# A change to a kernel

A Trainium2 kernel in raw Bass. Each change is traced through the code before it is run; then its result is given, and at the end why.

## The inputs

From the reference program:

~~~python
kernel_name = 'mk_seq_preln_d1_jaxref_r8_d2fe36'
~~~

The reference program's inputs, by name, type and shape:

~~~text
L0_attn_x: float32 [32, 256, 128]
L0_attn_norm_weight: float32 [128]
L0_attn_w_qkv: float32 [3072, 128]
L0_attn_w_out: float32 [128, 1024]
L0_attn_persist_mem: float32 [16, 4, 64]
L0_ffn_wf: float32 [128, 128]
L0_ffn_uf: float32 [128, 128]
L0_ffn_bf: float32 [128]
L0_ffn_wi: float32 [128, 128]
L0_ffn_ui: float32 [128, 128]
L0_ffn_bi: float32 [128]
L0_ffn_wc: float32 [128, 128]
L0_ffn_uc: float32 [128, 128]
L0_ffn_bc: float32 [128]
L0_ffn_wo: float32 [128, 128]
L0_ffn_uo: float32 [128, 128]
L0_ffn_bo: float32 [128]
L0_ffn_in_c: float32 [128]
~~~

## The kernel

This version passes the check below. Parts that the changes do not touch are left out, as marked.

~~~python
import concourse.bass as bass
from concourse import mybir
from contextlib import ExitStack
NB, NT, D = 32, 256, 128
NH, DH, NPM = 16, 64, 4
DI = NH * DH
P = 128
NPAIR = NH // 2
QT = NT // P
NKEY = NT + NPM
NEND = NKEY - 2 * P
Q1 = P - NPM
QE = NT - NEND
SCOL = NT + (NT - Q1)
CHUNKS = [(0, 0, 0), (1, Q1, NT)]
SW0 = P + NPM
WS = 64.0
RS = 256.0
LOWEST = -3e38
EPS_LN = 1e-5
EPS_RMS = 1.1920928955078125e-07
GATES = 3
CONSTS_F32 = [("ident", P), ("cos", 2 * NT), ("sin", 2 * NT), ("ones_sum", 4 * 32), ("ones_end", 2 * P),
              ("sel_shift_end", NH * NEND)]
CONSTS_CAST = [("sel_shift", NH), ("ident", P), ("mask_q", SW0 + NKEY), ("mask_end", NH * NEND),
               ("sel_pair", NPAIR * P)]
def const_slices(consts):
    at, out = 0, {}
    for name, n in consts:
        out[name] = (at, at + n)
        at += n
    return out, at
def wait(eng, sem, count):
    if isinstance(count, int) and count <= 0:
        return
    eng.wait_ge(sem, count)
def build(nc, x, x_last, w_qkv_t, w_out_t, norm_w, pm_k, pm_v, ffn_w, ffn_b, bo_row, consts_f32, consts_cast,
          out):
    f32, f16, bf16 = mybir.dt.float32, mybir.dt.float16, mybir.dt.bfloat16
    ALU = mybir.AluOpType
    ACT = mybir.ActivationFunctionType
    AX = mybir.AxisListType
    C32, _ = const_slices(CONSTS_F32)
    CS, NCONST = const_slices(CONSTS_CAST)
    ctx = ExitStack()
    with ctx:
        def sb(name, shape, dt):
            return ctx.enter_context(nc.sbuf_tensor(name, shape, dt))
        def sem(name):
            return ctx.enter_context(nc.semaphore(name))
# ... lines 51 to 66 left out
        cos = sb("cos", [P, 2 * NT], f32)
        sin = sb("sin", [P, 2 * NT], f32)
        ident_f = sb("ident_f", [P, P], f32)
        ident_b = sb("ident_b", [P, P], bf16)
        mask_q = sb("mask_q", [P, SW0 + NKEY], bf16)
        mask_end = sb("mask_end", [P, NH * NEND], bf16)
        sel_pair = sb("sel_pair", [P, NPAIR, P], f16)
        ones_sum = sb("ones_sum", [P, 4, 32], f32)
        ones_end = sb("ones_end", [P, 2, P], f32)
        bias_raw = sb("bias_raw", [P, 4], f32)
        bias_half = sb("bias_half", [P, 2], f32)
        nw = sb("nw", [P, 1], f32)
        bo_sb = sb("bo_sb", [1, D], f32)
        bo_one = sb("bo_one", [1, P], f32)
        pmk_raw = sb("pmk_raw", [P, NPAIR * NPM], f32)
        sh = sb("sh", [P, QT + 1, 6], f32)
        sh_mv = sb("sh_mv", [P, QT + 1, 2], f32)
        sh_u = sb("sh_u", [P, QT + 1], f32)
        sh_r = sb("sh_r", [P, QT + 1], f32)
        expo = sb("expo", [P, QT + 1], f32)
        gate_col = sb("gate_col", [P, NPAIR], f32)
        eps = sb("eps", [P, QT + 1], f32)
        one_e2 = sb("one_e2", [P, QT + 1], f32)
        e1_e2 = sb("e1_e2", [P, QT + 1], f32)
        carry = sb("carry", [P, NH + 3], f32)
        xn0 = sb("xn0", [P, (QT + 1) * D], f32)
        rope_a = sb("rope_a", [P, 4, 2 * NT], f32)
        rope_b = sb("rope_b", [P, 2, 2 * NT], f32)
        qk = sb("qk", [P, NH, 2 * NKEY], f32)
        k_end = sb("k_end", [P, 2, NPAIR * NEND], f32)
        qk_h = sb("qk_h", [P, NPAIR, 2 * NKEY], f16)
        v_sb = sb("v_sb", [P, 2, DI], f32)
        v_end = sb("v_end", [NPAIR * NEND, DI], f32)
        top = sb("top", [P, 2, QT, 2, 64], f32)
        masked = sb("masked", [P, 2, SW0 + NKEY], bf16)
        prob = sb("prob", [P, 4, 2, SCOL], f32)
        prob_add = sb("prob_add", [P, 4, 2, NT - Q1], f32)
        prob_end = sb("prob_end", [NPAIR * NEND, 2, NPAIR, NEND], f32)
        prob_end_sum = sb("prob_end_sum", [NPAIR * NEND, 2, NEND], f32)
        raw = sb("raw", [P, NPAIR, NT], f32)
        linv = sb("linv", [P, NT], f32)
        linv_hi = sb("linv_hi", [P, NT], f16)
        linv_lo = sb("linv_lo", [P, NT], f16)
        sx = sb("sx", [P, QT, 6], f32)
        sx_mv = sb("sx_mv", [P, QT, 2], f32)
        sx_b = sb("sx_b", [P, QT], f32)
        sx_r = sb("sx_r", [P, QT], f32)
        xn = sb("xn", [P, QT * D], f32)
        xt_hi = sb("xt_hi", [P, NT], f16)
        xt_lo = sb("xt_lo", [P, NT], f16)
        th = sb("th", [P, GATES, NT], f32)
        ga = sb("ga", [P, NT], f32)
        gb = sb("gb", [P, NT], f32)
        c2 = sb("c2", [P, NT], f32)
        c_hi = sb("c_hi", [P, NT], f16)
        c_lo = sb("c_lo", [P, NT], f16)
        cf = sb("cf", [P, QT * D], f32)
        v_end_dram = nc.dram_tensor("v_end_scratch", [P, DI], f32, kind="Internal").ap()
        bank = [ctx.enter_context(nc.psum_tensor(f"bank{i}", [P, 512], f32)) for i in range(8)]
        ps_proj = [bank[0], bank[1]]
        ps_st = [bank[2], bank[3]]
        ps_sm = bank[4]
        ps_pv = bank[5]
        ps_sum = bank[6]
        ps_misc = bank[7]
        S = {n: sem(n) for n in (
            "ld_x0 ld_x1 ld_x2 ld_x3 ld_w ld_wv ld_c ld_ident ld_rope ld_ffn ld_small ld_wo v_pm ld_end "
            "casts_act casts_dve casts_pool end_xn end_tr end_hi end_done ve_ready ve_copied ve_stored "
            "h_stats h_rstd h_xn h_tr h_hi_done h_lo_done "
            "qk_proj qk_read rope_mul rope_sum hi_done qk_done sm_ready max_done top_done top_tr top_copied "
            "st_ready exp_done causal_done prob_added pv_ready raw_done sum_ready linv_done r_ready norm_done y_ready x1_done "
            "v_ready v_done v_end sx_done sx_rstd xn_ready xt_ready xt_hi_done xt_lo_done gate_ready gate_read state_done "
            "end_exp end_summed k_end_done cf_ready cf_done fin_sum fin_sum_pool fin_tanh fin_out fin_out_pool stored "
            "dve_pro dve_s dve_h dve_b dve_c pool_h pool_b").split()}
        DVE_H, DVE_B, DVE_C, POOL_H = 1, 2, 1, 2
        SHUF = [i ^ 1 for i in range(32)]
        FIN, FIN_DVE_ADD, FIN_DVE_RES = 8, 6, 5
        FIN_ORDER = (0, 1, 6, 2, 3, 7, 4, 5)
        XCH = (0, 1, 4, NB // 2, NB)
        ld_x = [S[f"ld_x{i}"] for i in range(4)]
        x_d = x.rearrange("b (q p) d -> p b q d", p=P)
        out_d = out.rearrange("b (q p) d -> p b q d", p=P)
        def at3(t, b):
            return t[:, b, :] if isinstance(b, int) else t[:, bass.ds(b, 1), :].rearrange("p o n -> p (o n)")
        def at3s(t, b, lo, hi):
            return t[:, b, lo:hi] if isinstance(b, int) else t[:, bass.ds(b, 1), lo:hi].rearrange("p o n -> p (o n)")
        def iterations(eng, body):
            for j in (0, 1, 2):
                body(j, True, True, j >= 1, j >= 2)
            with eng.Fori(3, NB - 1) as j:
                body(j, True, True, True, True)
            body(NB - 1, False, True, True, True)
            body(NB, False, False, True, True)
            body(NB + 1, False, False, False, True)
        OWN = (slice(0, 64), slice(64, 128))
        def fin_add(eng, g):
            v = pre[:, 4 * g:4 * g + 4, :]
            return eng.tensor_tensor(v, v, cf[:, :].unsqueeze(1).to_broadcast([P, 4, QT * D]), ALU.add)
        def fin_res(eng, g):
            o = x_sb[:, 4 * g:4 * g + 4, :]
            return eng.tensor_tensor(o, o, pre[:, 4 * g:4 * g + 4, :], ALU.add)
        def top_bank(j, h):
            return ps_st[1] if h % 2 and (h > 12 or isinstance(j, int) and j == 0) else ps_sm
        block = ctx.enter_context(nc.Block())
        @block.sync
        def _(sp):
            def const_f32(t, name):
                return sp.dma_start(t, consts_f32[:, C32[name][0]:C32[name][1]])
            def load_x(i):
                lo, hi = XCH[i], XCH[i + 1]
                sp.dma_start(x_sb[:, lo:hi, :].rearrange("p b (q d) -> p b q d", q=QT),
                             x_d[:, lo:hi, :, :]).then_inc(ld_x[i], 16)
            sp.dma_start(x_end[:, :], x_last).then_inc(S["ld_end"], 16)
            load_x(0)
            const_f32(ident_f[:, :], "ident").then_inc(S["ld_ident"], 16)
            sp.dma_start(nw[:, :], norm_w).then_inc(S["ld_ident"], 16)
            sp.dma_start(bias_raw[:, :], ffn_b).then_inc(S["ld_ident"], 16)
            const_f32(cos[:, :], "cos").then_inc(S["ld_rope"], 16)
            const_f32(sin[:, :], "sin").then_inc(S["ld_rope"], 16)
            sp.dma_start(c_raw, consts_cast).then_inc(S["ld_c"], 16)
            sp.dma_start(pmk_raw[:, :], pm_k).then_inc(S["ld_small"], 16)
            sp.dma_start(bo_sb[:, :], bo_row).then_inc(S["ld_small"], 16)
            const_f32(ones_sum[:, :, :].rearrange("p c n -> p (c n)"), "ones_sum").then_inc(S["ld_small"], 16)
            const_f32(ones_end[:, :, :].rearrange("p e n -> p (e n)"), "ones_end").then_inc(S["ld_small"], 16)
            const_f32(k_end[:, :, :].rearrange("p e n -> p (e n)"), "sel_shift_end").then_inc(S["ld_small"], 16)
            load_x(1)
            sp.dma_start(f_raw, ffn_w).then_inc(S["ld_ffn"], 16)
            sp.dma_start(wo_sb[:, :, :], w_out_t.rearrange("(c p) d -> p c d", p=P)).then_inc(S["ld_wo"], 16)
            load_x(2)
            load_x(3)
            sp.wait_ge(S["ve_copied"], 2)
            sp.dma_start(v_end_dram, raw[:, 0:4, :].rearrange("p c n -> p (c n)")).then_inc(S["ve_stored"], 16)
            sp.wait_ge(S["ve_stored"], 16)
            def body(j, h, a, b, c):
                if not a:
                    return
                wait(sp, S["pv_ready"], NPAIR * j)
                src = v_end_dram[NEND * j:NEND * j + NEND, :] if isinstance(j, int) else v_end_dram[bass.ds(j * NEND, NEND), :]
                for s in range(NPAIR):
                    sp.dma_start(v_end[s * NEND:(s + 1) * NEND, :], src).then_inc(S["v_end"], 16)
                sp.wait_ge(S["v_done"], 4 * j + 2)
                sp.dma_start(v_sb[0:NPM, 0, :], pm_v).then_inc(S["v_pm"], 16)
            iterations(nc.sync, body)
            for g in (0, 1, 2, 6, 3, 7, 4, 5):
                if g < FIN_DVE_RES:
                    sp.wait_ge(S["fin_out"], g + 1)
                else:
                    sp.wait_ge(S["fin_out_pool"], (6, 7, 5).index(g) + 1)
                sp.dma_start(out_d[:, 4 * g:4 * g + 4, :, :],
                             x_sb[:, 4 * g:4 * g + 4, :].rearrange("p b (q d) -> p b q d", q=QT)).then_inc(S["stored"], 16)
            sp.wait_ge(S["stored"], 16 * FIN)
        @block.gpsimd
        def _(pool):
            G = nc.gpsimd
            G.memset(expo[:, :], -0.5).then_inc(S["casts_pool"], 1)
            G.memset(top[:, :, :, :, :], 0.0).then_inc(S["casts_pool"], 1)
            G.memset(h_hi[:, 0:NPM], 0.0).then_inc(S["casts_pool"], 1)
            G.memset(h_lo[:, 0:NPM], 0.0).then_inc(S["casts_pool"], 1)
            G.memset(bo_one[:, :], WS).then_inc(S["casts_pool"], 1)
            G.memset(eps[:, :], EPS_LN).then_inc(S["casts_pool"], 1)
            G.memset(one_e2[:, :], 1.0 + EPS_RMS).then_inc(S["casts_pool"], 1)
            G.memset(e1_e2[:, :], EPS_LN * EPS_RMS).then_inc(S["casts_pool"], 1)
            def factors(n, count, base):
                v, u = sh_mv[:, 0:n, 1], sh_u[:, 0:n]
                pool.wait_ge(S["h_stats"], count)
                G.tensor_tensor(u, v, one_e2[:, 0:n], ALU.mult).then_inc(S["pool_h"], 1)
                pool.wait_ge(S["pool_h"], base + 1)
                G.tensor_tensor(u, u, e1_e2[:, 0:n], ALU.add).then_inc(S["pool_h"], 1)
                pool.wait_ge(S["pool_h"], base + 2)
                G.tensor_tensor(sh_r[:, 0:n], u, expo[:, 0:n], ALU.pow).then_inc(S["h_rstd"], 1)
            pool.wait_ge(S["casts_pool"], 8)
            factors(QT + 1, 1, 0)
            pool.wait_ge(S["ld_rope"], 32)
            def causal(bj, s):
                pool.wait_ge(S["exp_done"], NH * bj + 2 * s + 2)
                G.tensor_tensor(gate_col[:, s:s + 1], expo[:, 0:1], expo[:, 0:1], ALU.mult)
                c0 = prob[:, s % 4, :, 0:P]
                c1 = prob[:, s % 4, :, NT:NT + P]
                G.affine_select(out=c0, in_=c0, compare_op=ALU.is_ge, fill=0.0, base=NPM,
                                pattern=[[0, 2], [1, P]], channel_multiplier=-1)
                G.affine_select(out=c1, in_=c1, compare_op=ALU.is_ge, fill=0.0, base=0,
                                pattern=[[0, 2], [1, P]], channel_multiplier=-1).then_inc(S["causal_done"], 1)
            def body(j, h, a, b, c):
                bj, cj = j - 1, j - 2
                for s in range(NPAIR):
                    if a:
                        pool.wait_ge(S["qk_read"], NPAIR * j + s + 1)
                        G.tensor_tensor(rope_b[:, s % 2, :], rope_b[:, s % 2, :], sin[:, :], ALU.mult).then_inc(S["rope_mul"], 1)
                    if b:
                        causal(bj, s)
                    if a:
                        pool.wait_ge(S["rope_mul"], NPAIR * j + s + 1)
                        G.tensor_tensor(rope_a[:, s % 4, :], rope_a[:, s % 4, :], rope_b[:, s % 2, :],
                                        ALU.add).then_inc(S["rope_sum"], 1)
                    if h and s == 3:
                        factors(QT, j + 2, POOL_H * (j + 1))
                    if c and s == 2:
                        pool.wait_ge(S["sx_done"], cj + 1)
                        G.tensor_tensor(sx_b[:, :], sx_mv[:, :, 1], eps[:, 0:QT], ALU.add).then_inc(S["pool_b"], 1)
                        pool.wait_ge(S["pool_b"], cj + 1)
                        G.tensor_tensor(sx_r[:, :], sx_b[:, :], expo[:, 0:QT], ALU.pow).then_inc(S["sx_rstd"], 1)
            iterations(nc.gpsimd, body)
            pool.wait_ge(S["cf_done"], 1)
            for g in range(FIN_DVE_ADD, FIN):
                fin_add(G, g).then_inc(S["fin_sum_pool"], 1)
            pool.wait_ge(S["x1_done"], NB)
            for g in (6, 7, 5):
                pool.wait_ge(S["fin_tanh"], FIN_ORDER.index(g) + 1)
                fin_res(G, g).then_inc(S["fin_out_pool"], 1)
        @block.scalar
        def _(act):
            A = nc.scalar
            act.dma_start(w_raw[:, 0:2 * DI], w_qkv_t[:, 0:2 * DI]).then_inc(S["ld_w"], 16)
            act.dma_start(w_raw[:, 2 * DI:3 * DI], w_qkv_t[:, 2 * DI:3 * DI]).then_inc(S["ld_wv"], 16)
            def cast(ins):
                ins.then_inc(S["casts_act"], 1)
            act.wait_ge(S["ld_ident"], 48)
            cast(A.activation(bias_half[:, :], bias_raw[:, 0:2], ACT.Copy, scale=0.5))
            act.wait_ge(S["ld_w"], 16)
            cast(A.activation(w_hi[:, 0:2 * DI], w_raw[:, 0:2 * DI], ACT.Copy, scale=WS))
            def h_high(count, read=0):
                act.wait_ge(S["h_tr"], count)
                wait(act, S["v_ready"], read)
                A.activation(h_hi[:, NPM:NKEY], ps_st[0][:, 0:NT], ACT.Copy, scale=nw[:, :]).then_inc(S["h_hi_done"], 1)
            h_high(1)
            act.wait_ge(S["end_tr"], 1)
            A.activation(h_end[:, 0, :], ps_sum[:, 0:P], ACT.Copy, scale=nw[:, :]).then_inc(S["end_hi"], 1)
            act.wait_ge(S["ld_wv"], 16)
            cast(A.activation(w_hi[:, 2 * DI:3 * DI], w_raw[:, 2 * DI:3 * DI], ACT.Copy, scale=WS))
            act.wait_ge(S["ld_c"], 16)
            def const(name):
                return c_raw[:, CS[name][0]:CS[name][1]]
            cast(A.copy(qk[:, :, NT:NT + NKEY], const("sel_shift").unsqueeze(2).to_broadcast([P, NH, NKEY])))
            cast(A.copy(ident_b[:, :], const("ident")))
            cast(A.copy(mask_q[:, :], const("mask_q")))
            act.wait_ge(S["ld_small"], 80)
            act.wait_ge(S["casts_act"], 4)
            pk = pmk_raw[:, :].rearrange("p (c n) -> p c n", c=NPAIR)
# ... lines 305 to 307 left out
            def late_casts():
                cast(A.copy(mask_end[:, :], const("mask_end")))
                cast(A.copy(sel_pair[:, :, :].rearrange("p c n -> p (c n)"), const("sel_pair")))
                act.wait_ge(S["ld_ffn"], 16)
                fr = f_raw.rearrange("p (g n) -> p g n", g=8)
                cast(A.activation(f_hi[:, 0:4, :], fr[:, 0:4, :], ACT.Copy, scale=WS))
                cast(A.activation(f_hi[:, 4:8, :], fr[:, 4:8, :], ACT.Copy, scale=WS / 2))
            def end_values():
                for u in range(2):
                    act.wait_ge(S["ve_ready"], u + 1)
                    A.activation(raw[:, 2 * u:2 * u + 2, :].rearrange("p c n -> p (c n)"), bank[6 + u][:, :], ACT.Copy,
                                 scale=1.0 / WS).then_inc(S["ve_copied"], 1)
            def hi(j, s):
                act.wait_ge(S["rope_sum"], NPAIR * j + s + 1)
                wait(act, S["sm_ready"], NH * (j - 1) + 2 * s + 2)
                A.activation(qk_h[:, s, :].rearrange("p (u n) -> p u n", u=2)[:, :, 0:NT],
                             rope_a[:, s % 4, :].rearrange("p (u n) -> p u n", u=2), ACT.Copy).then_inc(S["hi_done"], 1)
            def full(j, s):
                wait(act, S["st_ready"], NH * (j - 1) + 2 * s + 2)
                if isinstance(j, int) and j == 0 and s == 0:
                    act.wait_ge(S["casts_act"], 9)
                for e in range(2):
                    h, own = 2 * s + e, OWN[e]
                    ins = A.activation(qk[own, h, 0:2 * (NT + NPM)].rearrange("p (u n) -> p u n", u=2)[:, :, 0:NT],
                                       rope_a[own, s % 4, :].rearrange("p (u n) -> p u n", u=2), ACT.Copy)
                ins.then_inc(S["qk_done"], 1)
            def exp(bj, h):
                s = h // 2
                act.wait_ge(S["st_ready"], NH * bj + h + 1)
                if h % 2 == 0:
                    wait(act, S["sum_ready"], 4 * bj + (s - 4) // 2 + 1)
                if h == 2:
                    wait(act, S["pv_ready"], NPAIR * bj)
                    wait(act, S["end_summed"], bj)
                    A.activation(prob_end[:, :, :, :].rearrange("p e s q -> p (e s q)"),
                                 ps_st[0][0:NPAIR * NEND, SCOL:SCOL + NH * NEND], ACT.Exp).then_inc(S["end_exp"], 1)
                A.activation(prob[:, s % 4, h % 2, :], ps_st[h % 2][:, 0:SCOL], ACT.Exp).then_inc(S["exp_done"], 1)
            def spread_top(j, half, parities):
                act.wait_ge(S["top_tr"], 2 * j + half + 1)
                wait(act, S["st_ready"], NH * (j - 1) + NH // 2 * (half + 1))
                o = (ps_misc, ps_sm)[half]
                for e in parities:
                    h0, h1 = NH // 2 * half + e, NH // 2 * (half + 1)
                    ins = A.activation(qk[OWN[1 - e], h0:h1:2, 0:NT],
                                       o[OWN[1 - e], 0:NT].unsqueeze(1).to_broadcast([64, NPAIR // 2, NT]), ACT.Copy)
                if parities[-1] == 1:
                    ins.then_inc(S["top_copied"], 1)
            def raw_copy(bj, s):
                act.wait_ge(S["pv_ready"], NPAIR * bj + s + 1)
                if s == 0:
                    wait(act, S["y_ready"], bj)
                if isinstance(bj, int) and bj == 0 and s == 0:
                    act.wait_ge(S["ve_stored"], 16)
                A.activation(raw[:, s, :], ps_pv[:, 0:NT], ACT.Copy, scale=1.0 / RS).then_inc(S["raw_done"], 1)
            def body(j, h, a, b, c):
                bj, cj = j - 1, j - 2
                for s in range(NPAIR):
                    if a and s == 7:
                        hi(j, s - 1)
                    if b:
                        exp(bj, 2 * s)
                        exp(bj, 2 * s + 1)
                    if c and s == 4:
                        act.wait_ge(S["xt_ready"], cj + 1)
                        wait(act, S["gate_ready"], 2 * cj)
                        A.activation(xt_hi[:, :], ps_misc[:, 0:NT], ACT.Copy).then_inc(S["xt_hi_done"], 1)
                    if a and 1 <= s < 7:
                        hi(j, s - 1)
                    if a and s >= 1:
                        full(j, s - 1)
                    if isinstance(j, int) and j == 0 and s == 4:
                        end_values()
                        late_casts()
                    if c and s == 5:
                        act.wait_ge(S["gate_ready"], 2 * cj + 1)
                        wait(act, S["state_done"], cj)
                        A.activation(th[:, 0, :], ps_misc[:, 0:NT], ACT.Tanh, bias=bias_half[:, 0:1],
                                     scale=0.5 / WS)
                        A.activation(th[:, 1, :], ps_misc[:, NT:2 * NT], ACT.Tanh, bias=bias_half[:, 1:2],
                                     scale=0.5 / WS).then_inc(S["gate_read"], 1)
                        act.wait_ge(S["gate_ready"], 2 * cj + 2)
                        A.activation(th[:, 2, :], ps_proj[0][:, 0:NT], ACT.Tanh, bias=bias_raw[:, 2:3],
                                     scale=1.0 / WS)
                        A.activation(at3(pre, cj), ps_proj[0][:, NT:2 * NT], ACT.Copy).then_inc(S["gate_read"], 1)
                    if b and s >= 1:
                        raw_copy(bj, s - 1)
                    if a and s >= 6:
                        spread_top(j, 0, (s - 6,))
                if a:
                    def value_copy(n):
                        act.wait_ge(S["v_ready"], 4 * j + n + 1)
                        if n == 0:
                            wait(act, S["pv_ready"], NPAIR * j)
                        A.activation(v_sb[:, n // 2, (n % 2) * 512:(n % 2) * 512 + 512], ps_proj[n % 2][:, :], ACT.Copy,
                                     scale=1.0 / WS).then_inc(S["v_done"], 1)
                    hi(j, NPAIR - 1)
                    value_copy(0)
                if b:
                    raw_copy(bj, NPAIR - 1)
                if a:
                    for n in range(1, 4):
                        value_copy(n)
                if h:
                    h_high(j + 2, 4 * j + 4)
                if a:
                    full(j, NPAIR - 1)
                    act.wait_ge(S["qk_done"], NPAIR * j + NPAIR)
                    wait(act, S["st_ready"], NH * (j - 1) + 3)
                    for e in range(2):
                        ins = A.activation(k_end[OWN[e], e, :].rearrange("p (s n) -> p s n", s=NPAIR),
                                           qk[OWN[e], e::2, NKEY + QE:NKEY + NT], ACT.Copy)
                    ins.then_inc(S["k_end_done"], 1)
                    spread_top(j, 1, (0, 1))
# ... lines 421 to 434 left out
        def _(dve):
            V = nc.vector
            chain = [0]
            def link(ins):
                chain[0] += 1
                ins.then_inc(S["dve_pro"], 1)
                dve.wait_ge(S["dve_pro"], chain[0])
            def moments(src, mv, n):
                for q in range(n):
                    last = V.bn_aggr(mv[:, q, :], src[:, q, :])
                return last
            def normalise(q, src):
                return V.tensor_scalar(xn0[:, q * D:(q + 1) * D], src, sh_mv[:, q, 0:1], sh_r[:, q:q + 1],
                                       ALU.subtract, ALU.mult)
            def h_low(count):
                dve.wait_ge(S["h_hi_done"], count)
                V.scalar_tensor_tensor(h_lo[:, NPM:NKEY], ps_st[0][:, 0:NT], nw[:, :], h_hi[:, NPM:NKEY],
                                       ALU.mult, ALU.subtract).then_inc(S["h_lo_done"], 1)
            dve.wait_ge(S["ld_end"], 16)
            V.bn_stats(sh[:, QT, :], x_end[:, :])
            dve.wait_ge(ld_x[0], 16)
# ... lines 456 to 465 left out
            V.scalar_tensor_tensor(w_lo[:, 0:2 * DI], w_raw[:, 0:2 * DI], WS, w_hi[:, 0:2 * DI], ALU.mult,
                                   ALU.subtract).then_inc(S["casts_dve"], 1)
            dve.wait_ge(S["ld_rope"], 32)
            def end_low():
                dve.wait_ge(S["end_hi"], 1)
                V.scalar_tensor_tensor(h_end[:, 1, :], ps_sum[:, 0:P], nw[:, :], h_end[:, 0, :],
                                       ALU.mult, ALU.subtract).then_inc(S["end_done"], 1)
                dve.wait_ge(S["casts_act"], 3)
                V.scalar_tensor_tensor(w_lo[:, 2 * DI:3 * DI], w_raw[:, 2 * DI:3 * DI], WS, w_hi[:, 2 * DI:3 * DI],
                                       ALU.mult, ALU.subtract).then_inc(S["casts_dve"], 1)
            def scan_starts():
                dve.wait_ge(S["casts_act"], 13)
                fr = f_raw.rearrange("p (g n) -> p g n", g=8)
                for u, scale in ((0, WS), (4, WS / 2)):
                    V.scalar_tensor_tensor(f_lo[:, u:u + 4, :], fr[:, u:u + 4, :], scale, f_hi[:, u:u + 4, :], ALU.mult,
                                           ALU.subtract).then_inc(S["casts_dve"], 1)
                link(V.memset(c2[:, :], 2.0))
                link(V.tensor_scalar(c2[:, :], c2[:, :], bias_raw[:, 3:4], None, ALU.mult))
                link(V.tensor_copy(c_hi[:, :], c2[:, :]))
                link(V.tensor_tensor(c_lo[:, :], c2[:, :], c_hi[:, :], ALU.subtract))
            def body(j, h, a, b, c):
                bj, cj = j - 1, j - 2
                kh, kb, kc = [0], [0], [0]
                def carry_wait(column):
                    V.tensor_tensor(carry[:, column:column + 1], expo[:, 0:1], expo[:, 0:1], ALU.mult)
                def link_h(ins):
                    kh[0] += 1
                    ins.then_inc(S["dve_h"], 1)
                    dve.wait_ge(S["dve_h"], DVE_H * j + kh[0])
                def link_b(ins):
                    kb[0] += 1
                    ins.then_inc(S["dve_b"], 1)
                    dve.wait_ge(S["dve_b"], DVE_B * bj + kb[0])
                def link_c(ins):
                    kc[0] += 1
                    ins.then_inc(S["dve_c"], 1)
                    dve.wait_ge(S["dve_c"], DVE_C * cj + kc[0])
                def maxima(h):
                    dve.wait_ge(S["sm_ready"], NH * j + h + 1)
                    if h in (0, NH // 2):
                        wait(dve, S["top_tr"], 2 * (j - 1) + 1 + h // (NH // 2))
                        if isinstance(j, int) and j == 0:
                            dve.wait_ge(S["casts_pool"], 2)
                    carry_wait(h)
                    for q, c0, n in ((0, 0, SW0), (1, SW0, NKEY)):
                        ins = V.tensor_tensor_reduce(masked[:, h % 2, c0:c0 + n], top_bank(j, h)[:, c0:c0 + n], mask_q[:, c0:c0 + n], 1.0,
                                                     LOWEST, ALU.add, ALU.max, top[:, h // 8, q, 0, h:h + 1])
                    ins.then_inc(S["max_done"], 1)
                def copy_top(half):
                    n = NH // 2
                    dve.wait_ge(S["max_done"], NH * j + n * (half + 1))
                    V.tensor_copy(top[:, half, :, 1, n * half:n * half + n],
                                  top[:, half, :, 0, n * half:n * half + n]).then_inc(S["top_done"], 1)
                def add_chunks(s):
                    dve.wait_ge(S["causal_done"], NPAIR * bj + s + 1)
                    wait(dve, S["sum_ready"], 4 * bj + (s - 4) // 2 + 1)
                    V.tensor_tensor(prob_add[:, s % 4, :, :], prob[:, s % 4, :, Q1:NT], prob[:, s % 4, :, NT:SCOL],
                                    ALU.add).then_inc(S["prob_added"], 1)
                def divide(n):
                    dve.wait_ge(S["r_ready"], 4 * cj + n + 1)
                    if n == 0:
                        dve.wait_ge(S["raw_done"], NPAIR * cj + NPAIR)
                    r = (ps_pv, ps_sum)[n % 2]
                    o = raw[:, 2 * n:2 * n + 2, :].rearrange("p c n -> p (c n)")
                    V.tensor_tensor(o, r[:, :], o, ALU.mult).then_inc(S["norm_done"], 1)
                for s in range(NPAIR):
                    if isinstance(j, int) and j == 0:
                        if s == 1:
                            end_low()
                        if s == 6:
                            scan_starts()
                    if a:
                        if s >= 2 and b:
                            maxima(2 * s - 4)
                        dve.wait_ge(S["qk_proj"], NPAIR * j + s + 1)
                        wait(dve, S["qk_done"], NPAIR * j + s - 3)
                        wait(dve, S["rope_sum"], NPAIR * j + s - 1)
                        V.tensor_tensor(rope_a[:, s % 4, :], ps_proj[s % 2][:, :], cos[:, :], ALU.mult)
                        V.stream_shuffle(rope_b[:, s % 2, :], ps_proj[s % 2][:, :], SHUF).then_inc(S["qk_read"], 1)
                        if s >= 2 and not b:
                            maxima(2 * s - 4)
                    if b and s == 2:
                        dve.wait_ge(S["end_exp"], bj + 1)
                        wait(dve, S["sum_ready"], 4 * bj)
                        V.tensor_reduce(prob_end_sum[:, :, :], prob_end[:, :, :, :].rearrange("p e s q -> p e q s"), AX.X,
                                        ALU.add).then_inc(S["end_summed"], 1)
                    if c and s <= 1:
                        divide(2 * s)
                        divide(2 * s + 1)
                    if a and s >= 2:
                        maxima(2 * s - 3)
                    if c and s == 3:
                        dve.wait_ge(S["sx_rstd"], cj + 1)
                        wait(dve, S["xt_ready"], cj)
                        for q in range(QT):
                            last = V.tensor_scalar(xn[:, q * D:(q + 1) * D], at3s(x_sb, cj, q * D, (q + 1) * D),
                                                   sx_mv[:, q, 0:1], sx_r[:, q:q + 1], ALU.subtract, ALU.mult)
                        last.then_inc(S["xn_ready"], 1)
                    if a and s == 5:
                        copy_top(0)
                    if h and s == 0:
                        if isinstance(j, int):
                            for i in range(1, 4):
                                if j == (0 if i == 1 else 2):
# ... lines 570 to 595 left out
                    if c and s == 6:
                        dve.wait_ge(S["gate_read"], 2 * cj + 2)
                        V.scalar_tensor_tensor(ga[:, :], th[:, 0, :], 1.0, c2[:, :], ALU.add, ALU.mult).then_inc(S["dve_s"], 1)
                        V.scalar_tensor_tensor(gb[:, :], th[:, 1, :], 1.0, th[:, 2, :], ALU.add, ALU.mult).then_inc(S["dve_s"], 1)
                    if c and s == 7:
                        dve.wait_ge(S["dve_s"], 4 * cj + 2)
                        V.scalar_tensor_tensor(c2[:, :], ga[:, :], 0.5, gb[:, :], ALU.mult, ALU.add).then_inc(S["dve_s"], 1)
                if a:
                    maxima(12)
# ... lines 605 to 639 left out
        def _(pe):
            T = nc.tensor
            pe.wait_ge(S["ld_ident"], 48)
            def transpose_x(j):
                pe.wait_ge(S["h_xn"], j + 1)
                for q in range(QT):
                    last = T.transpose(ps_st[0][:, q * P:(q + 1) * P], xn0[:, q * D:(q + 1) * D], ident_f[:, :])
                last.then_inc(S["h_tr"], 1)
# ... lines 648 to 650 left out
            SPLIT = [(0, 0), (0, 1), (1, 0)]
            H, W, FW = (h_hi, h_lo), (w_hi, w_lo), (f_hi, f_lo)
            pe.wait_ge(S["casts_dve"], 1)
            def end_values():
                pe.wait_ge(S["end_done"], 1)
                pe.wait_ge(S["casts_dve"], 2)
                for u in range(2):
                    for i, (p, q) in enumerate(SPLIT):
                        last = T.matmul(bank[6 + u][:, :], h_end[:, p, :], W[q][:, 2 * DI + u * 512:2 * DI + u * 512 + 512],
                                        start=(i == 0), stop=(i == 2))
                    last.then_inc(S["ve_ready"], 1)
            def project(j, s):
                if s == 0:
                    pe.wait_ge(S["h_lo_done"], j + 1)
                if s >= 2:
                    pe.wait_ge(S["qk_read"], NPAIR * j + s - 1)
                else:
                    wait(pe, S["v_done"], 4 * j - 1 + s)
                for u in range(2):
                    col = u * DI + s * P
                    for i, (p, q) in enumerate(SPLIT):
                        last = T.matmul(ps_proj[s % 2][:, u * NT:(u + 1) * NT], W[q][:, col:col + P],
                                        H[p][:, NPM:NKEY], start=(i == 0), stop=(i == 2))
                last.then_inc(S["qk_proj"], 1)
            def values(j, n):
                if n < 2:
                    pe.wait_ge(S["qk_read"], NPAIR * j + 7 + n)
                else:
                    pe.wait_ge(S["v_done"], 4 * j + n - 1)
                kc, col = n // 2, 2 * DI + (n % 2) * 512
                for i, (p, q) in enumerate(SPLIT):
                    last = T.matmul(ps_proj[n % 2][:, :], H[p][:, kc * P:kc * P + P], W[q][:, col:col + 512],
                                    start=(i == 0), stop=(i == 2))
                last.then_inc(S["v_ready"], 1)
            def scores_for_max(j, h):
                s, e = h // 2, h % 2
                if e == 0:
                    pe.wait_ge(S["hi_done"], NPAIR * j + s + 1)
                ps = top_bank(j, h)
                two_banks = h > 12 or isinstance(j, int) and j == 0
                wait(pe, S["max_done"], NH * j + h - (1 if two_banks else 0))
                if h == 13:
                    wait(pe, S["exp_done"], NH * (j - 1) + NH)
                if h == 0:
                    wait(pe, S["top_copied"], 2 * j)
                for q, c0, n in ((0, 0, SW0), (1, SW0, NKEY)):
                    last = T.matmul(ps[:, c0:c0 + n], qk_h[OWN[e], s, q * P:(q + 1) * P], qk_h[OWN[e], s, NT:NT + n],
                                    start=True, stop=True)
                last.then_inc(S["sm_ready"], 1)
            def transpose_top(j, half):
                pe.wait_ge(S["top_done"], 2 * j + half + 1)
                if half == 0:
                    wait(pe, S["gate_read"], 2 * (j - 2) + 1)
                o = (ps_misc, ps_sm)[half]
                for q in range(QT):
                    last = T.transpose(o[:, q * P:(q + 1) * P], top[:, half, q, :, :].rearrange("p a b -> p (a b)"),
                                       ident_f[:, :])
                last.then_inc(S["top_tr"], 1)
            def scores_t(bj, h):
                s, e = h // 2, h % 2
                if isinstance(bj, int) and bj == 0 and h == 0:
                    pe.wait_ge(S["ld_small"], 80)
                    pe.wait_ge(S["ld_wo"], 16)
                if h == 0:
                    pe.wait_ge(S["top_copied"], 2 * bj + 1)
                if h == 2:
                    pe.wait_ge(S["top_copied"], 2 * bj + 2)
                if e == 0:
                    pe.wait_ge(S["qk_done"], NPAIR * bj + s + 1)
                wait(pe, S["exp_done"], NH * bj + h - 1)
                ps = ps_st[e]
                for kc, q0, c0 in CHUNKS:
# ... lines 723 to 732 left out
            def attend(bj, s):
                pe.wait_ge(S["causal_done"], NPAIR * bj + s + 1)
                wait(pe, S["raw_done"], NPAIR * bj + s)
                if s == 0:
                    pe.wait_ge(S["v_done"], 4 * bj + 4)
                    pe.wait_ge(S["v_end"], 16 * NPAIR * (bj + 1))
                    pe.wait_ge(S["v_pm"], 16 * (bj + 1))
                    pe.wait_ge(S["end_exp"], bj + 1)
                    wait(pe, S["norm_done"], 4 * bj)
                for kc, q0, c0 in CHUNKS:
                    for e in range(2):
# ... lines 744 to 765 left out
            def spread(bj, n):
                if n == 0:
                    pe.wait_ge(S["linv_done"], bj + 1)
                    pe.wait_ge(S["raw_done"], NPAIR * bj + NPAIR)
                if n >= 2:
                    pe.wait_ge(S["norm_done"], 4 * bj + n - 1)
                r = (ps_pv, ps_sum)[n % 2]
                for u in range(2):
                    T.matmul(r[:, u * NT:(u + 1) * NT], sel_pair[:, 2 * n + u, :], linv_hi[:, :], start=True, stop=False)
                    last = T.matmul(r[:, u * NT:(u + 1) * NT], sel_pair[:, 2 * n + u, :], linv_lo[:, :],
                                    start=False, stop=True)
                last.then_inc(S["r_ready"], 1)
            def project_out(bj, n, b):
                pe.wait_ge(S["norm_done"], 4 * bj + n + 1)
                if n == 0 and b:
                    pe.wait_ge(S["top_copied"], 2 * (bj + 1) + 1)
                for s in (2 * n, 2 * n + 1):
                    for q in range(QT):
                        last = T.matmul(ps_misc[:, q * D:(q + 1) * D], raw[:, s, q * P:(q + 1) * P], wo_sb[:, s, :],
                                        start=(s == 0 and q == 0), stop=(s == NPAIR - 1 and q == QT - 1),
                                        skip_group_check=True)
                if n == 3:
                    last.then_inc(S["y_ready"], 1)
            def transpose_xn(cj):
                pe.wait_ge(S["xn_ready"], cj + 1)
                for q in range(QT):
                    last = T.transpose(ps_misc[:, q * P:(q + 1) * P], xn[:, q * D:(q + 1) * D], ident_f[:, :])
                last.then_inc(S["xt_ready"], 1)
            def gates(j, cj, a):
                pe.wait_ge(S["xt_lo_done"], cj + 1)
                wait(pe, S["state_done"], cj)
                X, C = (xt_hi, xt_lo), (c_hi, c_lo)
                if a:
                    pe.wait_ge(S["qk_read"], NPAIR * j + 5)
                for g in range(GATES):
                    o = (ps_misc, ps_proj[0])[g // 2][:, (g % 2) * NT:(g % 2) * NT + NT]
# ... lines 802 to 812 left out
            def body(j, h, a, b, c):
                bj, cj = j - 1, j - 2
                for s in range(NPAIR):
                    if a and s >= 2 and b:
                        scores_for_max(j, 2 * s - 4)
                    if a:
                        if c and s == 6:
                            pe.wait_ge(S["gate_read"], 2 * cj + 2)
                        project(j, s)
                    if c and s == 4:
                        transpose_xn(cj)
                    if isinstance(j, int) and j == 0 and s == 3:
                        end_values()
                    if a and s >= 2 and not b:
                        scores_for_max(j, 2 * s - 4)
                    if c and s == 1:
                        spread(cj, 0)
                        spread(cj, 1)
                    if b:
                        scores_t(bj, 2 * s)
                    if c and s == 1:
                        project_out(cj, 0, b)
                        spread(cj, 2)
                    if a and s >= 2:
                        scores_for_max(j, 2 * s - 3)
                    if b:
                        scores_t(bj, 2 * s + 1)
                    if a and s == 6:
                        transpose_top(j, 0)
                    if c and s == 1:
                        project_out(cj, 1, b)
                        spread(cj, 3)
                        project_out(cj, 2, b)
                        project_out(cj, 3, b)
                    if c and s == 5:
                        gates(j, cj, a)
                    if b and s >= 1:
                        attend(bj, s - 1)
                        if s in (3, 5, 7):
                            sums(bj, (s - 3) // 2)
                if isinstance(j, int) and j == 0:
                    pe.wait_ge(S["casts_pool"], 8)
                    pe.wait_ge(S["casts_act"], 13)
                    pe.wait_ge(S["ve_copied"], 2)
                if isinstance(j, int) and j == 1:
                    pe.wait_ge(S["casts_dve"], 4)
                for n in range(4):
                    if a:
                        scores_for_max(j, 12 + n)
                        values(j, n)
                    if b and n == 0:
                        attend(bj, NPAIR - 1)
                if h:
                    wait(pe, S["exp_done"], NH * bj + NH - 1)
                    transpose_x(j + 1)
                if b:
                    sums(bj, 3)
                if a:
                    transpose_top(j, 1)
            iterations(nc.tensor, body)
            pe.wait_ge(S["state_done"], NB)
            C = (c_hi, c_lo)
            for t in range(QT):
                o = ps_misc[:, t * D:(t + 1) * D]
                for i, (p, q) in enumerate(SPLIT):
                    T.matmul(o, C[p][:, t * P:(t + 1) * P], FW[q][:, 7, :], start=(i == 0), stop=False)
                last = T.matmul(o, bo_one[:, :], bo_sb[:, :], start=False, stop=True)
            last.then_inc(S["cf_ready"], 1)
def constants():
    import numpy as np
    packed = []
    for consts in (CONSTS_F32, CONSTS_CAST):
        cols, n = const_slices(consts)
        packed.append((cols, np.zeros((P, n), np.float32)))
    def put(name, a):
        for cols, c in packed:
            if name in cols:
                c[:a.shape[0], cols[name][0]:cols[name][1]] = a
    f = np.arange(0, DH, 2, dtype=np.float32) / np.float32(DH)
    inv = (np.float32(1.0) / np.power(np.float32(10000.0), f)).astype(np.float32)
    ang = np.arange(NT, dtype=np.float32)[:, None] * inv[None, :]
    ang = np.repeat(ang, 2, axis=1).T
    sign = np.where(np.arange(DH) % 2 == 0, -1.0, 1.0).astype(np.float32)[:, None]
    both = np.array([DH ** -0.5, 1.0], np.float32) / np.float32(WS)
    put("cos", np.concatenate([np.tile(np.cos(ang), (2, 1)) * f for f in both], axis=1))
    put("sin", np.concatenate([np.tile(np.sin(ang) * sign, (2, 1)) * f for f in both], axis=1))
    put("ident", np.eye(P, dtype=np.float32))
    p = np.arange(P)[:, None]
    mask = np.zeros((P, SW0 + NKEY))
    mask[:, 0:SW0] = np.where(np.arange(SW0)[None, :] > p + NPM, -1e30, 0.0)
    mask[:, SW0 + P:] = mask[:, 0:SW0]
    put("mask_q", mask)
    n = NPAIR * NEND
    row, col = np.arange(n)[:, None], np.arange(n)[None, :]
    own = (row // NEND == col // NEND) & (row % NEND <= col % NEND)
    put("mask_end", np.tile(np.where(own, 0.0, -1e30), (1, 2)))
    sel = np.zeros((P, NPAIR, P))
    shift, shift_end, ones_end = np.zeros((P, NH)), np.zeros((P, 2, n)), np.zeros((P, 2, P))
    for h in range(NH):
        sel[32 * (h % 4) + h // 4, h // 2, 64 * (h % 2):64 * (h % 2) + 64] = 1.0
        s, e = h // 2, h % 2
        shift[64 * (1 - e) + h, h] = -1.0
        shift_end[64 * (1 - e) + h, e, s * NEND:(s + 1) * NEND] = -1.0
        ones_end[s * NEND:(s + 1) * NEND, e, 32 * (h % 4) + h // 4:32 * (h % 4) + 32:4] = 1.0 / RS
    put("sel_pair", sel.reshape(P, -1))
    put("sel_shift", shift)
    put("sel_shift_end", shift_end.reshape(P, -1))
    put("ones_end", ones_end.reshape(P, -1))
    ones = np.zeros((P, 4, 32))
    for g in range(4):
        ones[:, g, g::4] = 1.0 / RS
    put("ones_sum", ones.reshape(P, -1))
    return [c for _, c in packed]
def kernel(**inputs):
    import numpy as np
    import concourse.bacc as bacc
    from concourse import mybir as mb
    from concourse.bass_utils import run_bass_kernel_spmd
    a = {k[3:]: np.asarray(v) for k, v in inputs.items()}
    pm = a["attn_persist_mem"]
    c_f32, c_cast = constants()
# ... lines 934 to 950 left out
    args = [nc.dram_tensor(k, v.shape, mb.dt.from_np(v.dtype), kind="ExternalInput").ap() for k, v in arrays.items()]
    args.append(nc.dram_tensor("out", (NB, NT, D), mb.dt.float32, kind="ExternalOutput").ap())
# ... lines 953 to 956 left out
~~~

## The check

Each version is built for the chip and then run in the instruction-level simulator with its race detector on. The run must end, and the outputs must be finite and agree with the reference within bounds. A version can fail by a data race, a semaphore race, a deadlock, NaN or inf, wrong values, a read of memory that it has not written, or a refusal by the build. The simulator fills memory that was never written with NaN and refuses most reads of bytes that still belong to an earlier tile. The race detector takes semaphore waits and drains, with what follows from them, as order. Queue order serves between TensorE's matmuls and transposes, except in the row-tile case below; on another engine it does not order a compute instruction's write after an earlier compute instruction's read, whatever the distance. It also counts as data races, when nothing orders them, two engines on one PSUM bank and 32-partition quadrant, reads included; two matmuls from different row tiles of one tiling mode into one bank and quadrant; and two Pool instructions in which different Q7 cores both read or both write the same 16 partitions, the cores being counted from each operand's start partition. A wait on an engine's compute instruction covers its earlier compute instructions. Most reads of SBUF or PSUM bytes last written under another tensor's name are refused, padding included.

## Change 1, to the kernel above

~~~diff
--- before.py
+++ after.py
@@ -92,6 +92,7 @@
         xn0 = sb("xn0", [P, (QT + 1) * D], f32)
         rope_a = sb("rope_a", [P, 4, 2 * NT], f32)
         rope_b = sb("rope_b", [P, 2, 2 * NT], f32)
+        rope_c = sb("rope_c", [P, 2, 2 * NT], f32)
         qk = sb("qk", [P, NH, 2 * NKEY], f32)
         k_end = sb("k_end", [P, 2, NPAIR * NEND], f32)
         qk_h = sb("qk_h", [P, NPAIR, 2 * NKEY], f16)
@@ -130,16 +131,16 @@
         ps_sum = bank[6]
         ps_misc = bank[7]
         S = {n: sem(n) for n in (
-            "ld_x0 ld_x1 ld_x2 ld_x3 ld_w ld_wv ld_c ld_ident ld_rope ld_ffn ld_small ld_wo v_pm ld_end "
+            "sp_tick ld_x0 ld_x1 ld_x2 ld_x3 ld_w ld_wv ld_c ld_ident ld_rope ld_ffn ld_small ld_wo v_pm ld_end "
             "casts_act casts_dve casts_pool end_xn end_tr end_hi end_done ve_ready ve_copied ve_stored "
             "h_stats h_rstd h_xn h_tr h_hi_done h_lo_done "
-            "qk_proj qk_read rope_mul rope_sum hi_done qk_done sm_ready max_done top_done top_tr top_copied "
+            "qk_proj qk_read swapped0 swapped1 rope_sum hi_done qk_done sm_ready max_done top_done top_tr top_copied "
             "st_ready exp_done causal_done prob_added pv_ready raw_done sum_ready linv_done r_ready norm_done y_ready x1_done "
             "v_ready v_done v_end sx_done sx_rstd xn_ready xt_ready xt_hi_done xt_lo_done gate_ready gate_read state_done "
             "end_exp end_summed k_end_done cf_ready cf_done fin_sum fin_sum_pool fin_tanh fin_out fin_out_pool stored "
             "dve_pro dve_s dve_h dve_b dve_c pool_h pool_b").split()}
         DVE_H, DVE_B, DVE_C, POOL_H = 1, 2, 1, 2
-        SHUF = [i ^ 1 for i in range(32)]
+        swapped = [S["swapped0"], S["swapped1"]]
         FIN, FIN_DVE_ADD, FIN_DVE_RES = 8, 6, 5
         FIN_ORDER = (0, 1, 6, 2, 3, 7, 4, 5)
         XCH = (0, 1, 4, NB // 2, NB)
@@ -194,17 +195,30 @@
             sp.dma_start(wo_sb[:, :, :], w_out_t.rearrange("(c p) d -> p c d", p=P)).then_inc(S["ld_wo"], 16)
             load_x(2)
             load_x(3)
-            sp.wait_ge(S["ve_copied"], 2)
-            sp.dma_start(v_end_dram, raw[:, 0:4, :].rearrange("p c n -> p (c n)")).then_inc(S["ve_stored"], 16)
-            sp.wait_ge(S["ve_stored"], 16)
+            def swap(j, s):
+                sp.wait_ge(S["qk_read"], NPAIR * j + s + 1)
+                sp.sem_inc(S["sp_tick"], 1)
+                wait(sp, S["rope_sum"], NPAIR * j + s - 1)
+                sp.sem_inc(S["sp_tick"], 1)
+                for i in range(2):
+                    sp.dma_start(rope_c[i::2, s % 2, :], rope_b[1 - i::2, s % 2, :]).then_inc(swapped[s % 2], 16)
             def body(j, h, a, b, c):
                 if not a:
                     return
+                for s in range(NPAIR):
+                    swap(j, s)
+                    if isinstance(j, int) and j == 0 and s == 5:
+                        sp.wait_ge(S["ve_copied"], 2)
+                        sp.dma_start(v_end_dram, raw[:, 0:4, :].rearrange("p c n -> p (c n)")).then_inc(S["ve_stored"], 16)
+                if isinstance(j, int) and j == 0:
+                    sp.wait_ge(S["ve_stored"], 16)
                 wait(sp, S["pv_ready"], NPAIR * j)
+                sp.sem_inc(S["sp_tick"], 1)
                 src = v_end_dram[NEND * j:NEND * j + NEND, :] if isinstance(j, int) else v_end_dram[bass.ds(j * NEND, NEND), :]
                 for s in range(NPAIR):
                     sp.dma_start(v_end[s * NEND:(s + 1) * NEND, :], src).then_inc(S["v_end"], 16)
                 sp.wait_ge(S["v_done"], 4 * j + 2)
+                sp.sem_inc(S["sp_tick"], 1)
                 sp.dma_start(v_sb[0:NPM, 0, :], pm_v).then_inc(S["v_pm"], 16)
             iterations(nc.sync, body)
             for g in (0, 1, 2, 6, 3, 7, 4, 5):
@@ -236,7 +250,6 @@
                 G.tensor_tensor(sh_r[:, 0:n], u, expo[:, 0:n], ALU.pow).then_inc(S["h_rstd"], 1)
             pool.wait_ge(S["casts_pool"], 8)
             factors(QT + 1, 1, 0)
-            pool.wait_ge(S["ld_rope"], 32)
             def causal(bj, s):
                 pool.wait_ge(S["exp_done"], NH * bj + 2 * s + 2)
                 G.tensor_tensor(gate_col[:, s:s + 1], expo[:, 0:1], expo[:, 0:1], ALU.mult)
@@ -249,14 +262,11 @@
             def body(j, h, a, b, c):
                 bj, cj = j - 1, j - 2
                 for s in range(NPAIR):
-                    if a:
-                        pool.wait_ge(S["qk_read"], NPAIR * j + s + 1)
-                        G.tensor_tensor(rope_b[:, s % 2, :], rope_b[:, s % 2, :], sin[:, :], ALU.mult).then_inc(S["rope_mul"], 1)
                     if b:
                         causal(bj, s)
                     if a:
-                        pool.wait_ge(S["rope_mul"], NPAIR * j + s + 1)
-                        G.tensor_tensor(rope_a[:, s % 4, :], rope_a[:, s % 4, :], rope_b[:, s % 2, :],
+                        pool.wait_ge(swapped[s % 2], 32 * (NPAIR // 2 * j + s // 2 + 1))
+                        G.tensor_tensor(rope_a[:, s % 4, :], rope_a[:, s % 4, :], rope_c[:, s % 2, :],
                                         ALU.add).then_inc(S["rope_sum"], 1)
                     if h and s == 3:
                         factors(QT, j + 2, POOL_H * (j + 1))
@@ -539,9 +549,9 @@
                             maxima(2 * s - 4)
                         dve.wait_ge(S["qk_proj"], NPAIR * j + s + 1)
                         wait(dve, S["qk_done"], NPAIR * j + s - 3)
-                        wait(dve, S["rope_sum"], NPAIR * j + s - 1)
+                        wait(dve, swapped[s % 2], 32 * (NPAIR // 2 * j + s // 2))
                         V.tensor_tensor(rope_a[:, s % 4, :], ps_proj[s % 2][:, :], cos[:, :], ALU.mult)
-                        V.stream_shuffle(rope_b[:, s % 2, :], ps_proj[s % 2][:, :], SHUF).then_inc(S["qk_read"], 1)
+                        V.tensor_tensor(rope_b[:, s % 2, :], ps_proj[s % 2][:, :], sin[:, :], ALU.mult).then_inc(S["qk_read"], 1)
                         if s >= 2 and not b:
                             maxima(2 * s - 4)
                     if b and s == 2:
@@ -892,7 +902,7 @@
     inv = (np.float32(1.0) / np.power(np.float32(10000.0), f)).astype(np.float32)
     ang = np.arange(NT, dtype=np.float32)[:, None] * inv[None, :]
     ang = np.repeat(ang, 2, axis=1).T
-    sign = np.where(np.arange(DH) % 2 == 0, -1.0, 1.0).astype(np.float32)[:, None]
+    sign = np.where(np.arange(DH) % 2 == 0, 1.0, -1.0).astype(np.float32)[:, None]
     both = np.array([DH ** -0.5, 1.0], np.float32) / np.float32(WS)
     put("cos", np.concatenate([np.tile(np.cos(ang), (2, 1)) * f for f in both], axis=1))
     put("sin", np.concatenate([np.tile(np.sin(ang) * sign, (2, 1)) * f for f in both], axis=1))
~~~

### Trace

1. Hunks in order.
 - SBUF: `rope_c [P, 2, 2*NT]` f32 is added, 4,096 bytes per partition.
 - Semaphores: `sp_tick`, `swapped0` and `swapped1` come in, `rope_mul` goes out. The list `SHUF` is dropped.
 - SP: the `v_end_dram` store moves into body j = 0, after s = 5. `swap(j, s)` is added: two SBUF-to-SBUF DMAs per s, plus `sp_tick` increments.
 - Pool: the `ld_rope` wait, the `sin` multiply and the `qk_read` and `rope_mul` waits go. The add now reads `rope_c` behind `swapped[s % 2]`.
 - DVE: the `rope_sum` wait becomes a `swapped` wait, and the shuffle becomes a multiply by `sin` into `rope_b`.
 - Host: the sign of `sin` is flipped.

2. Space. The printed tensors, with `rope_c`, come to 123,984 bytes per partition. Lines 51 to 66 are left out, so the rest is inferred from use: `x_sb` 32,768, `pre` 32,768, `w_hi` and `w_lo` 12,288, `wo_sb` 4,096, `f_hi` and `f_lo` 4,096, `h_hi` and `h_lo` 1,040, `x_end` and `h_end` 1,024. That makes 212,064. It takes `w_raw`, `c_raw` and `f_raw` to be views, as the use of the last two without a slice suggests. The Trainium skill's SBUF page gives about 208 KiB usable, about 212,800 bytes, which leaves about 750. Rounding the small tensors to 32 bytes costs about 400. It fits on this reckoning, though narrowly, and the hidden shapes stay unconfirmed.

3. Arithmetic. Before, even partition p got x[p]·cos + x[p+1]·(−sin). Now `rope_b[p+1]` = x[p+1]·sin', with sin' negative on odd partitions, and `rope_c[0::2] <- rope_b[1::2]` brings it to p: −x[p+1]·sin. An odd p gets +x[p−1]·sin from `rope_c[1::2] <- rope_b[0::2]`. `np.repeat(ang, 2, axis=1)` gives both partners one angle, and the `both` factor goes by column half. The sums agree.

4. Operand legality. The new `V.tensor_tensor(rope_b, ps_proj, sin, mult)` has one PSUM input and one SBUF input, fp32 out to SBUF: allowed. The DMA operands step two partitions in dim 0, with 2,048 contiguous bytes in the last dim. The Trainium skill's DMA page faults later dims that step partitions; here only the leading dim does. Each side has 64 partitions: 0, 2, …, 126 against 1, 3, …, 127. Descriptors are few, far below 65,535 per engine. There is no cast.

5. Who loads `sin` for DVE? `dve.wait_ge(S["ld_rope"], 32)` stands before the DVE loop and covers both tables. Pool's removed `ld_rope` wait guarded only the multiply that went with it.

6. `rope_b` slots. DVE at j = 0, s = 0 and 1 waits for 0, which `wait` skips; these are first uses. At s = 2 it waits `swapped0` >= 32, both DMAs of s = 0. At s = 7 it waits `swapped1` >= 96, those of s = 1, 3, 5. At j = 1, s = 0 it waits 128: s = 0, 2, 4, 6 of j = 0. At j = 31, s = 6 it waits 32·(124 + 3) = 4,064. Each reuse therefore follows the complete reads of its slot. The read side has `sp.wait_ge(S["qk_read"], NPAIR * j + s + 1)` before the DMA.

7. `rope_c` slots. SP waits `rope_sum` >= 8j + s − 1 before overwriting slot s % 2. At s = 2 this is 1, Pool's add of s = 0; at j = 1, s = 0 it is 7, the add of s = 6; at j = 1, s = 1 it is 8, the add of s = 7. Pool reads only after 32·(4j + s//2 + 1), that is, both DMAs, so all 128 partitions are written. The two DMAs write interleaved but disjoint partitions, and nothing needs to order them. Only a tracker using bounding ranges would see an overlap there.

8. Does Pool's add still follow DVE's write of `rope_a`, with its own `qk_read` wait gone? DVE writes `rope_a`, then `rope_b` with `qk_read`; SP waits on that before issuing; the DMA's completion raises `swapped`; Pool waits on it. The wait on `qk_read` covers the earlier DVE instruction, so the chain holds.

9. Does dropping DVE's `rope_sum` wait expose `rope_a[s % 4]`? DVE keeps `wait(dve, S["qk_done"], NPAIR * j + s - 3)`. At s = 4 that is 1, `full(0, 0)`; at j = 1, s = 0 it is 5, `full(0, 4)`. ACT issues `hi(j, s)`, with its `rope_sum` wait for that add, before `full(j, s)`. Thus Pool's add, the `hi` read and the `full` read of s − 4 all come before the new write. Other Pool-to-DVE data travels on `casts_pool`, `causal_done`, `h_rstd` and `sx_rstd`, none of them removed.

10. Can a `swapped` wait be met by the wrong increments? Two DMAs share one semaphore, and the Trainium skill warns that a count can be filled by a later DMA. Here the waits ask for all 32 of the pair. The next pair on that semaphore, s + 2, is issued only after `qk_read` of s + 2, which lies behind DVE's wait for pair s, and after `rope_sum` >= 8j + s + 1, behind Pool's wait for pair s. No later increment can precede either wait. `sp_tick` is never waited on; it ends at 18·32 = 576.

11. Does the moved store block SP at j = 0? After swap(0, 5), SP waits `ve_copied` >= 2. ACT runs `end_values` in slot s = 4, after `full(0, 3)`, which needs the add of s = 3 and hence swap(0, 3), already issued. ACT also needs `ve_ready` from PE, in its slot s = 3 after `project(0, 3)`; that needs `end_done` and `casts_dve` >= 2, from DVE's `end_low` at s = 1. None of these needs swap 6 or 7. DVE's `scan_starts` at s = 6 needs `casts_act` >= 13, from `late_casts` right after `end_values`. SP then resumes swaps 6 and 7 and waits `ve_stored` before the first `v_end` load. ACT's overwrite of `raw` keeps its own `ve_stored` wait.

12. Do SP's tail waits now hold up rope in a cycle? At j = 1: swaps 0 to 7, then `pv_ready` >= 8, then `v_done` >= 6. `attend(0, 0)` to `attend(0, 7)` run in PE's body 1 and need `v_end` >= 128 and `v_pm` >= 16, which SP raised in body 0. `attend(0, 7)` follows `scores_for_max(1, 12)` and `values(1, 0)`, needing `hi_done` 15 and `qk_read` 15, both served by swaps that precede SP's wait. `value_copy(0)` follows `hi(1, 7)`, which needs swap(1, 7), also before it. Nothing there waits on swap(2, 0). A middle trip j = 10 has the same relations. At j = 31 the tail ends, body 32 returns at `not a`, and SP goes on to the stores.

13. Is a cycle possible inside the s loop? Before, `rope_sum` of s needed `qk_read` of s, which needed `rope_sum` of s − 2. Now swap(s) takes both those edges. Pool's `causal(bj, s)` still precedes the add of s and depends on `exp_done` for bj only. `scores_t(bj, …)` itself waits for `qk_done` of bj, an earlier image, so the order is likely acyclic.

14. Neighbours. Pool's add has no Pool predecessor writing its operands, and all its operands start at partition 0, so the Q7 cores align. DVE's two multiplies write different tensors and read one bank; `qk_read` on the second still releases the bank to PE. Uses in attend, body, gates, kernel, scores_t and sums are partly left out and are not guessed at.

15. Weighing. No fault was found. The riskiest new access is DVE's overwrite of `rope_b` while SP's DMA may read it, closed by `wait(dve, swapped[s % 2], 32 * (NPAIR // 2 * j + s // 2))`. What doubt remains concerns the narrow space total and the interleaved-partition DMAs. The forecast is a pass.

Verdict before the run: it passes the check (chance of passing: 80 in 100).

### Result

The version passed the check. It also gave the right result on a Trainium2 chip.

## Why change 1 passed

A near version deadlocked:

~~~text
DeadlockException: Deadlock detected!
simulate(): machine quiescent with 51 timeline(s) still parked — deadlock:
  core 0 I-1707: parked on SemWait { wait: SyncWait { sync_type: semaphore, id: 133, ant_name: Some("swapped"), wait_mode: sem_ge_imm, wait_value: Some(32), wait_reg: None }, receive_overhead_ns: 7 }
  core 0 I-2842: parked on SemWait { wait: SyncWait { sync_type: semaphore, id: 135, ant_name: Some("hi_done"), wait_mode: sem_ge_imm, wait_value: Some(1), wait_reg: None }, receive_overhead_ns: 29 }
[cut]
~~~

From that version to this one (the hunks that bear on the fault; 5 others are left out):

~~~diff
--- before.py
+++ after.py
@@ -195,7 +196,4 @@
             load_x(2)
             load_x(3)
-            sp.wait_ge(S["ve_copied"], 2)
-            sp.dma_start(v_end_dram, raw[:, 0:4, :].rearrange("p c n -> p (c n)")).then_inc(S["ve_stored"], 16)
-            sp.wait_ge(S["ve_stored"], 16)
             def swap(j, s):
                 sp.wait_ge(S["qk_read"], NPAIR * j + s + 1)
@@ -210,4 +208,9 @@
                 for s in range(NPAIR):
                     swap(j, s)
+                    if isinstance(j, int) and j == 0 and s == 5:
+                        sp.wait_ge(S["ve_copied"], 2)
+                        sp.dma_start(v_end_dram, raw[:, 0:4, :].rearrange("p c n -> p (c n)")).then_inc(S["ve_stored"], 16)
+                if isinstance(j, int) and j == 0:
+                    sp.wait_ge(S["ve_stored"], 16)
                 wait(sp, S["pv_ready"], NPAIR * j)
                 sp.sem_inc(S["sp_tick"], 1)
~~~

The place that could most easily have broken is SP's in-order queue, which now feeds rope through `swap` and also stores `v_end_dram`. The store waits `ve_copied` >= 2. ACT raises that in `end_values()` at j = 0, s = 4, after `hi(0, 3)`, which waits `rope_sum` >= 4 and so needs swaps 0 to 3. The line that keeps it right is `if isinstance(j, int) and j == 0 and s == 5:`, which puts the wait behind swap(0, 5).

The near version kept `sp.wait_ge(S["ve_copied"], 2)` before any swap. SP then waits for ACT, ACT's `hi(0, 0)` for Pool's add, and Pool for a swap SP never issues. The message fits: `swapped` >= 32 is likely Pool's wait at s = 0, though DVE's at s = 2 would have the same value if it counts pairs on the one semaphore (neither line is printed); `hi_done` >= 1 is PE's `scores_for_max(0, 0)`. PE, parked there at s = 2, also never reaches `end_values()` at s = 3. The rule comes from the code: a queue's wait must not depend on that queue's later instructions.

The near version's single `swapped` had a second risk (not run, since the deadlock came first): swap(0, 1) can be in flight with swap(0, 0), so its increments could help fill 32. The DMA page of the Trainium skill warns of this; `swapped[s % 2]` separates the pairs.

The trace in hindsight. The forecast was right. Step 11 decided it: it followed `ve_copied` back to swap(0, 3) and found no need of swaps 6 or 7. Step 10 closed the shared-count risk.

Step 14 is false in "has no Pool predecessor writing its operands": Pool's add of s − 4 wrote the same `rope_a[:, s % 4, :]`. It does no harm, because that add is ordered through `rope_sum`, ACT's `full`, `qk_done` and DVE's rewrite.

The other numbers recount, among them 123,984, 212,064, 4,064 and 576. Step 2 rested on shapes in left-out lines. The pass settles its space doubt and the doubt over the two interleaved-partition DMAs.

To carry over. When a change moves work onto a queue that already holds a blocking wait, trace who raises that wait and whether the raiser needs work placed later on the same queue. When DMAs in flight together signal completion, check that no wait can be filled by the other slot's increments.
